# A change to a kernel

A Trainium2 kernel in raw Bass. Each change is traced through the code before it is run; then its result is given, and at the end why.

## The inputs

From the reference program:

~~~python
kernel_name = 'mk_seq_preln_d1_jaxref_r8_e2c8a8'
~~~

The reference program's inputs, by name, type and shape:

~~~text
L0_attn_x: float32 [8, 256, 128]
L0_attn_Wqkv: float32 [3072, 128]
L0_attn_bqkv: float32 [3072]
L0_attn_Wout: float32 [128, 1024]
L0_attn_bout: float32 [128]
L0_attn_rel_k_emb: float32 [129, 64]
L0_attn_rel_v_emb: float32 [129, 64]
L0_attn_alphas_raw: float32 [3, 16]
L0_ffn_base_w: float32 [128, 128]
L0_ffn_base_b: float32 [128]
L0_ffn_lora_A: float32 [128, 8]
L0_ffn_lora_B: float32 [8, 8, 128]
L0_ffn_router_w: float32 [8, 128]
L0_ffn_router_b: float32 [8]
~~~

## The kernel

This version passes the check below. Parts that the changes do not touch are left out, as marked.

~~~python
import numpy as np
import concourse.bass as bass
from concourse import mybir
from contextlib import ExitStack
def preln_attention_ffn(nc: bass.Bass, x_d, wqkv_d, bv_d, wout_d, bout_d, relk_d, relv_d, alphas_d,
                        wffn_d, bffn_d, lorab_d, out_d):
    f32, bf16 = mybir.dt.float32, mybir.dt.bfloat16
    ALU, ACT = mybir.AluOpType, mybir.ActivationFunctionType
    AX = mybir.AxisListType
    B, N, DIM = x_d.shape
    P = 128
    DH = relv_d.shape[1]
    VOCAB = relv_d.shape[0]
    MAXREL = (VOCAB - 1) // 2
    NP = wqkv_d.shape[0]
    H = 2 * NP
    ORDER = alphas_d.shape[1] // H
    TOPK = 32
    ROUNDS = TOPK // 8
    SCALE = DH ** -0.5
    E_ = 8
    R_ = lorab_d.shape[0] // E_
    SCALING = 16 / R_
    EPS = 1e-5
    T = N // P
    TILES = B * T
    HEADS = B * H
    BODY = 4
    ITS = HEADS // BODY
    LOW = -3.0e38
    WIN = 192
    EXT = 2 * P + MAXREL - 1
    EDGE0, EDGE1 = MAXREL - 1, P - 1
    FFN = DIM + E_ + R_
    LATE = P + 2 * ORDER
    xT_d = nc.dram_tensor("xT_scratch", (P, B * N), f32).ap()
    cols_d = nc.dram_tensor("cols_scratch", (P, NP * 4), f32).ap()
    late_d = nc.dram_tensor("late_scratch", (NP, LATE), f32).ap()
    band_d = [nc.dram_tensor(f"band_scratch{i}", (P, T * EXT), f32).ap() for i in range(BODY)]
    diag_d = [nc.dram_tensor(f"diag_scratch{i}", (P, T * 2 * P), f32).ap() for i in range(BODY)]
    ctx = ExitStack()
    with ctx:
        def sb(name, shape, dt=f32):
            return ctx.enter_context(nc.sbuf_tensor(name, shape, dt))
        def sem(name):
            return ctx.enter_context(nc.semaphore(name))
        ident = sb("ident", [P, P])
# ... lines 48 to 54 left out
        late_sb = sb("late_sb", [1, NP, LATE])
# ... lines 56 to 58 left out
        x_sb = sb("x_sb", [P, TILES, DIM])
        stats = sb("stats", [P, TILES, 6])
        mv = sb("mv", [P, TILES, 2])
        std = sb("std", [P, TILES])
        rstd = sb("rstd", [P, TILES])
        xn = sb("xn", [P, TILES, DIM])
        xnT = sb("xnT", [P, B * N])
# ... lines 66 to 73 left out
        skew = [sb(f"skew{i}", [P, T, N]) for i in range(BODY)]
# ... lines 75 to 92 left out
        res = sb("res", [P, HEADS, T, DH])
        wout = sb("wout", [P, NP, DIM])
        bout = sb("bout", [P, DIM])
        wffn = sb("wffn", [P, FFN])
        bffn = sb("bffn", [P, DIM + E_])
        lorab = sb("lorab", [E_ * R_, DIM])
        rcur = [sb(f"rcur{t}", [P, H, DH]) for t in range(T)]
        rT = [sb(f"rT{t}", [P, NP, P]) for t in range(T)]
        y_sb = x_sb
        agg = [sb(f"agg{t}", [P, 2]) for t in range(T)]
        yn = [sb(f"yn{t}", [P, DIM]) for t in range(T)]
        ynT = [sb(f"ynT{t}", [P, P]) for t in range(T)]
        base = [sb(f"base{t}", [P, FFN]) for t in range(T)]
        lmax = [sb(f"lmax{t}", [P, 1]) for t in range(T)]
        gate = [sb(f"gate{t}", [P, E_]) for t in range(T)]
        gsum = [sb(f"gsum{t}", [P, 2]) for t in range(T)]
        gbf = [sb(f"gbf{t}", [P, E_], bf16) for t in range(T)]
        z_sb = [sb(f"z_sb{t}", [P, P]) for t in range(T)]
        zT = [sb(f"zT{t}", [E_ * R_, P]) for t in range(T)]
        o_sb = [sb(f"o_sb{t}", [P, DIM]) for t in range(T)]
        def pb(name):
            return ctx.enter_context(nc.psum_tensor(name, [P, 512], f32))
        ps_s, ps_t, ps_g, ps_qk, ps_p, ps_v = (pb(n) for n in ("ps_s", "ps_t", "ps_g", "ps_qk", "ps_p", "ps_v"))
        ps_r = ctx.enter_context(nc.psum_tensor("ps_r", [P, T, 512], f32))
        ps_x, ps_e, ps_f = [ps_s, ps_qk], [ps_t, ps_g], [ps_p, ps_v]
        ps_y = [ps_r[:, t, 0:DIM] for t in range(T)]
        consts_in = sem("consts_in")
        x_in = sem("x_in")
        made = sem("made")
        scratch_zero = sem("scratch_zero")
        tables = sem("tables")
        alpha_exp = sem("alpha_exp")
        tables_out = sem("tables_out")
        dve_p = sem("dve_p")
        std_done = sem("std_done")
        xn_done = sem("xn_done")
        xnT_ready = sem("xnT_ready")
        xnT_saved = sem("xnT_saved")
        xT_out = sem("xT_out")
# ... lines 132 to 136 left out
        band_out = [sem(f"band_out{i}") for i in range(BODY)]
        skew_in = [sem(f"skew_in{i}") for i in range(BODY)]
        s_ready, s_saved = sem("s_ready"), sem("s_saved")
        s_added = sem("s_added")
# ... lines 141 to 152 left out
        summed = sem("summed")
        passed = sem("passed")
        xb_done = sem("xb_done")
        rcur_done = sem("rcur_done")
        rT_ready, rT_saved = sem("rT_ready"), sem("rT_saved")
        y_ready, y_done = sem("y_ready"), sem("y_done")
        y_stats = sem("y_stats")
        std2_done = sem("std2_done")
        yn_done, ynT_ready, ynT_saved = sem("yn_done"), sem("ynT_ready"), sem("ynT_saved")
        f_ready, f_saved = sem("f_ready"), sem("f_saved")
        lmax_done, gate_exp = sem("lmax_done"), sem("gate_exp")
        z_done, zT_ready, zT_saved = sem("z_done"), sem("zT_ready"), sem("zT_saved")
        l_ready, o_done = sem("l_ready"), sem("o_done")
        out_sent = [sem(f"out_sent{t}") for t in range(T)]
        block = ctx.enter_context(nc.Block())
        def sweep(eng, slot):
            for it in (-1, 0, 1):
                for s in range(BODY):
                    slot(it, s)
            with eng.Fori(2, ITS - 2) as it:
                for s in range(BODY):
                    slot(it, s)
            for it in (ITS - 2, ITS - 1, ITS):
                for s in range(BODY):
                    slot(it, s)
        def there(it, s):
            return not isinstance(it, int) or 0 <= BODY * it + s < HEADS
        def wait(eng, semaphore, each, it, s):
            if not isinstance(it, int) or BODY * it + s >= 0:
                eng.wait_ge(semaphore, it * (BODY * each) + (s + 1) * each)
        def wait_pair(eng, semaphore, each, it, s):
            if not isinstance(it, int) or BODY * it + s >= 0:
                eng.wait_ge(semaphore, it * (2 * each) + (s // 2 + 1) * each)
        def wait_dma(eng, ring, it, s):
            if not isinstance(it, int) or BODY * it + s >= 0:
                eng.wait_ge(ring[s % BODY], it * 16 + (s // BODY + 1) * 16)
        def wait_pair_dma(eng, ring, each, it, s):
            if not isinstance(it, int) or BODY * it + s >= 0:
                p = s // 2
                eng.wait_ge(ring[p % 2], it * each + (p // 2 + 1) * each)
        def batches(eng, body):
            body(0)
            with eng.Fori(1, B) as b:
                body(b)
        def reach(eng, semaphore, value):
            if not isinstance(value, int) or value > 0:
                eng.wait_ge(semaphore, value)
        def settle(eng):
            eng.sem_inc(passed)
        CONSTS = 13
        MADE = 7 + BODY
        @block.sync
        def _(sp):
            sp.dma_start(x_sb[:], x_d.rearrange("b (t p) d -> p (b t) d", p=P)).then_inc(x_in, 16)
            for dst, src in ((relk[0:DH, :], relk_d), (relk[DH:P, :], relk_d), (relv[:, 0, :], relv_d[0:P, :]), (relv[:, 1, :], relv_d[0:P, :]),
                             (relv0[:], relv_d[P:P + 1, :].to_broadcast([P, DH])),
# ... lines 209 to 212 left out
                             (bffn[:], bffn_d.to_broadcast([P, DIM + E_])), (lorab[:], lorab_d)):
                sp.dma_start(dst, src).then_inc(consts_in, 16)
            sp.wait_ge(made, MADE)
            for i in range(BODY):
                sp.dma_start(diag_d[i], zeros[:]).then_inc(scratch_zero, 16)
            sp.wait_ge(tables, 1)
            sp.dma_start(cols_d, colt[:].rearrange("p h c -> p (h c)")).then_inc(tables_out, 16)
            sp.dma_start(late_d.rearrange("h c -> (h c)").unsqueeze(0), late_sb[:].rearrange("p h c -> p (h c)")).then_inc(tables_out, 16)
            sp.wait_ge(xnT_saved, TILES // 4)
            sp.dma_start(xT_d, xnT[:]).then_inc(xT_out, 16)
            sp.wait_ge(xT_out, 16)
            sp.wait_ge(tables_out, 32)
            sp.wait_ge(scratch_zero, 16 * BODY)
            def load_pair(it, s):
                par = (s // 2) % 2
                pair = it * 2 + s // 2
                hp, b = pair % NP, pair // NP
                wait_pair(sp, v_ready, 1, it, s - 4)
                settle(sp)
                wait_pair(sp, qk_saved, 5, it, s - 4)
                settle(sp)
                sp.dma_start(w_sb[par][:], wqkv_d[bass.ds(hp, 1), :, 0:3 * P].rearrange("h p c -> p (h c)")
                             ).then_inc(pair_in[par], 16)
                sp.dma_start(cols[par][:], cols_d[:, bass.ds(hp * 4, 4)]).then_inc(pair_in[par], 16)
                sp.dma_start(xT[par][:], xT_d[:, bass.ds(b * N, N)]).then_inc(pair_in[par], 16)
            def load_late(it, s):
                par = (s // 2) % 2
                hp = (it * 2 + s // 2) % NP
                wait_pair(sp, v_biased, 1, it, s - 4)
                settle(sp)
                wait(sp, u_done, 1, it, s - 3)
                settle(sp)
                wait(sp, r3_saved, 1, it, s - 3)
                settle(sp)
                wait(sp, summed, 3, it, s - 3)
                settle(sp)
                sp.dma_start(late[par][:], late_d[bass.ds(hp, 1), :].to_broadcast([P, LATE])
                             ).then_inc(late_in[par], 16)
            load_pair(0, 0)
            def slot(it, s):
                if there(it, s + 2):
                    r = (s + 2) % BODY
                    wait_dma(sp, band_out, it, s + 2)
                    settle(sp)
                    wait(sp, s_added, 1, it, s + 2 - BODY)
                    src = bass.AP(band_d[r].tensor, P - 1, [[T * EXT - 1, P], [EXT, T], [1, WIN]])
                    dst = bass.AP(skew[r][:].tensor, 0, [[T * N, P], [N + MAXREL, T], [1, WIN]])
                    sp.dma_start(dst, src).then_inc(skew_in[r], 16)
                if there(it, s - 1):
                    r = (s - 1) % BODY
                    wait(sp, normed, T, it, s - 1)
                    settle(sp)
                    wait_dma(sp, diag_in, it, s - 1 - BODY)
                    src = a_sb[r][:].rearrange("p t n -> p (t n)")
                    src = bass.AP(src.tensor, 0, [[T * N, P], [N + MAXREL, T], [1, WIN]])
                    dst = bass.AP(diag_d[r].tensor, MAXREL, [[T * 2 * P, P], [WIN, T], [1, WIN]])
                    sp.dma_start(dst, src).then_inc(diag_out[r], 16)
                if s % 2 == 0 and there(it, s):
                    load_late(it, s)
                if s % 2 == 1 and there(it, s + 5):
                    load_pair(it, s + 5)
                if there(it, s - 1):
                    r = (s - 1) % BODY
                    wait_dma(sp, diag_out, it, s - 1)
                    settle(sp)
                    wait(sp, g_ready, 1, it, s - 1 - BODY)
                    src = bass.AP(diag_d[r].tensor, 1, [[T * 2 * P + 1, P], [2 * P, T], [1, P]])
                    sp.dma_start(diag[r][:, :, 1:P + 1], src).then_inc(diag_in[r], 16)
                if there(it, s + 3):
                    r = (s + 3) % BODY
                    wait(sp, band_saved, 5, it, s + 3)
                    settle(sp)
                    wait_dma(sp, skew_in, it, s + 3 - BODY)
                    sp.dma_start(band_d[r], band[r][:]).then_inc(band_out[r], 16)
            sweep(sp, slot)
            def send(b):
                for t in range(T):
                    reach(sp, o_done, b * T + (t + 1))
                    settle(sp)
                    sp.dma_start(out_d[bass.ds(b, 1), t * P:(t + 1) * P, :].rearrange("b p d -> p (b d)"),
                                 o_sb[t][:]).then_inc(out_sent[t], 16)
            batches(sp, send)
            for t in range(T):
                sp.wait_ge(out_sent[t], 16 * B)
        @block.gpsimd
        def _(pool):
            nc.gpsimd.memset(ones[:], 1.0).then_inc(made, 1)
            pool.wait_ge(made, 1)
            nc.gpsimd.affine_select(out=ident[:], in_=ones[:, 0:P], compare_op=ALU.is_equal, fill=0.0, base=0,
                                    pattern=[[-1, P]], channel_multiplier=1).then_inc(made, 1)
            for a, n, base in ((0, MAXREL, -MAXREL), (MAXREL, WIN, P - MAXREL)):
                nc.gpsimd.affine_select(out=left[:, a:a + n], in_=ones[:, 0:n], compare_op=ALU.is_ge, fill=0.0,
                                        base=base, pattern=[[-1, n]], channel_multiplier=1).then_inc(made, 1)
            nc.gpsimd.memset(v1[:], 0.0).then_inc(made, 1)
            nc.gpsimd.memset(v2[:], 0.0).then_inc(made, 1)
            for i in range(BODY):
                nc.gpsimd.memset(skew[i][:], 0.0).then_inc(made, 1)
            nc.gpsimd.memset(zeros[:], 0.0).then_inc(made, 1)
            pool.wait_ge(x_in, 16)
            pool.wait_ge(consts_in, 16 * CONSTS)
            pool.wait_ge(made, MADE)
            def slot(it, s):
                if there(it, s - 1):
# ... lines 316 to 341 left out
                if there(it, s - 3):
# ... lines 343 to 358 left out
                    nc.gpsimd.tensor_tensor(res[:, bass.ds(it * BODY + (s - 3), 1), :, :].rearrange("p k t d -> p (k t d)"),
                                            u1[:].rearrange(flat), u23[:].rearrange(flat), ALU.add).then_inc(summed, 1)
            sweep(pool, slot)
            pool.wait_ge(xn_done, TILES)
            nc.gpsimd.tensor_tensor(x_sb[:], x_sb[:], bout[:].unsqueeze(1).to_broadcast([P, TILES, DIM]),
                                    ALU.add).then_inc(xb_done, 1)
            pool.wait_ge(summed, 3 * HEADS)
            def gather(b):
                for t in range(T):
                    reach(pool, rT_ready, (b - 1) * (2 * T) + (2 * t + 2))
                    nc.gpsimd.tensor_copy(rcur[t][:], res[:, bass.ds(b * H, H), t, :]).then_inc(rcur_done, 1)
            batches(pool, gather)
        @block.scalar
        def _(act):
            act.wait_ge(consts_in, 16 * CONSTS)
            nc.scalar.activation(late_sb[:, :, P:LATE], al_sb[:].rearrange("p (h c) -> p h c", h=NP), ACT.Exp,
                                 scale=-1.0).then_inc(alpha_exp, 1)
            act.wait_ge(dve_p, 2 * TILES + 1)
            nc.scalar.activation(std[:], mv[:, :, 1], ACT.Sqrt).then_inc(std_done, 1)
            for g in range(TILES // 4):
                act.wait_ge(xnT_ready, g + 1)
                nc.scalar.copy(xnT[:, g * 4 * P:(g + 1) * 4 * P], ps_x[g % 2][:]).then_inc(xnT_saved, 1)
            def slot(it, s):
                def alpha(j):
                    c = P + (s % 2) * ORDER + j
                    return late[((s - 2) // 2) % 2][:, c:c + 1]
# ... lines 385 to 478 left out
            def save_res(b):
                for t in range(T):
                    for half in range(2):
                        reach(act, y_ready, (b - 1) * T + (t + 1))
                        act.wait_ge(rT_ready, b * (2 * T) + (2 * t + half + 1))
                        nc.scalar.copy(rT[t][:, half * NP // 2:(half + 1) * NP // 2, :].rearrange("p h n -> p (h n)"),
                                       ps_x[half][:]).then_inc(rT_saved, 1)
            batches(act, save_res)
            act.wait_ge(y_stats, 1)
            nc.scalar.activation(std[:], mv[:, :, 1], ACT.Sqrt).then_inc(std2_done, 1)
            def second(b):
                for t in range(T):
                    act.wait_ge(ynT_ready, b * T + (t + 1))
                    nc.scalar.copy(ynT[t][:], ps_e[t][:, 0:P]).then_inc(ynT_saved, 1)
                    act.wait_ge(lmax_done, b * T + (t + 1))
                    nc.scalar.activation(gate[t][:], base[t][:, DIM:DIM + E_], ACT.Exp, bias=lmax[t][:, 0:1],
                                         scale=1.0, accum_out=gsum[t][:, 0:1]).then_inc(gate_exp, 1)
                    act.wait_ge(zT_ready, b * T + (t + 1))
                    nc.scalar.mul(zT[t][:], ps_e[t][0:E_ * R_, P:2 * P], SCALING).then_inc(zT_saved, 1)
            batches(act, second)
        @block.vector
        def _(dve):
            steps = [0]
            def own(ins):
                steps[0] += 1
                ins.then_inc(dve_p, 1)
                dve.wait_ge(dve_p, steps[0])
            dve.wait_ge(x_in, 16)
            for i in range(TILES):
                own(nc.vector.bn_stats(stats[:, i, :], x_sb[:, i, :]))
                own(nc.vector.bn_aggr(mv[:, i, :], stats[:, i, :]))
            own(nc.vector.tensor_scalar(mv[:, :, 1], mv[:, :, 1], EPS, None, ALU.add))
            dve.wait_ge(consts_in, 16 * CONSTS)
            own(nc.vector.tensor_tensor(relv[:], relv[:], relv0[:].unsqueeze(1).to_broadcast([P, 2, DH]), ALU.subtract))
            own(nc.vector.tensor_copy(colt[:, :, 0], bqk[:, :, 0]))
# ... lines 514 to 522 left out
            own(nc.vector.reciprocal(late_sb[:, :, P:LATE], late_sb[:, :, P:LATE]))
            for t in range(T):
                last = nc.vector.memset(z_sb[t][:], 0.0)
            last.then_inc(tables, 1)
            dve.wait_ge(std_done, 1)
            own(nc.vector.reciprocal(rstd[:], std[:]))
            for i in range(TILES):
                nc.vector.tensor_scalar(xn[:, i, :], x_sb[:, i, :], mv[:, i, 0:1], rstd[:, i:i + 1],
                                        ALU.subtract, ALU.mult).then_inc(xn_done, 1)
            STEPS = T * (2 * ROUNDS - 1)
            def divide(it, s):
                wait(dve, normed, T, it, s - 2)
                wait(dve, masked, T, it, s)
                nc.vector.reciprocal(rinv[s % 2][:], rsum[s % 2][:]).then_inc(rinv_done, 1)
            def slot(it, s):
                if there(it, s - 1) and not there(it, s):
# ... lines 539 to 543 left out
                def own_step(i):
                    dve.wait_ge(top_step, i + 1)
# ... lines 546 to 574 left out
                for t in range(T):
                    own_step(step - T + t)
                    nc.vector.scalar_tensor_tensor(a_sb[r][:, t, :], s_sb[r][:, t, :],
                                                   m[:, t, TOPK - 1:TOPK], e_sb[par][:, t, :], ALU.is_ge, ALU.mult,
                                                   accum_out=rsum[par][:, t:t + 1]).then_inc(masked, 1)
            sweep(dve, slot)
            dve.wait_ge(xb_done, 1)
            base_steps = steps[0]
            def add_attention(b):
                for t in range(T):
                    i = b * T + t
                    dve.wait_ge(y_ready, b * T + (t + 1))
                    y = y_sb[:, bass.ds(i, 1), :].rearrange("p i d -> p (i d)")
                    nc.vector.tensor_tensor(y, ps_y[t], y, ALU.add).then_inc(y_done, 1)
                    dve.wait_ge(y_done, b * T + (t + 1))
                    settle(dve)
                    nc.vector.bn_stats(stats[:, t, :], y).then_inc(dve_p, 1)
                    dve.wait_ge(dve_p, b * (3 * T) + (base_steps + 3 * t + 1))
                    settle(dve)
                    nc.vector.bn_aggr(agg[t][:], stats[:, t, :]).then_inc(dve_p, 1)
                    dve.wait_ge(dve_p, b * (3 * T) + (base_steps + 3 * t + 2))
                    settle(dve)
                    nc.vector.tensor_copy(mv[:, bass.ds(i, 1), :].rearrange("p i d -> p (i d)"), agg[t][:]).then_inc(dve_p, 1)
                    dve.wait_ge(dve_p, b * (3 * T) + (base_steps + 3 * t + 3))
            batches(dve, add_attention)
            nc.vector.tensor_scalar(mv[:, :, 1], mv[:, :, 1], EPS, None, ALU.add).then_inc(y_stats, 1)
            dve.wait_ge(std2_done, 1)
            base2 = base_steps + 3 * TILES
            nc.vector.reciprocal(rstd[:], std[:]).then_inc(dve_p, 1)
            dve.wait_ge(dve_p, base2 + 1)
            def second(b):
                for t in range(T):
                    i = b * T + t
                    k0 = base2 + 1 + 3 * t
                    y = y_sb[:, bass.ds(i, 1), :].rearrange("p i d -> p (i d)")
                    nc.vector.tensor_scalar(yn[t][:], y, mv[:, bass.ds(i, 1), 0:1].rearrange("p i d -> p (i d)"),
                                            rstd[:, bass.ds(i, 1)], ALU.subtract, ALU.mult).then_inc(yn_done, 1)
                    dve.wait_ge(f_ready, b * T + (t + 1))
                    nc.vector.tensor_tensor(base[t][:, 0:DIM + E_], ps_f[t][:, 0:DIM + E_], bffn[:],
                                            ALU.add).then_inc(dve_p, 1)
                    nc.vector.tensor_copy(base[t][:, DIM + E_:FFN], ps_f[t][:, DIM + E_:FFN]).then_inc(dve_p, 1)
                    dve.wait_ge(dve_p, b * (3 * T) + (k0 + 2))
                    nc.vector.tensor_reduce(lmax[t][:], base[t][:, DIM:DIM + E_], AX.X, ALU.max, negate=True).then_inc(lmax_done, 1)
                    dve.wait_ge(gate_exp, b * T + (t + 1))
                    nc.vector.reciprocal(gsum[t][:, 1:2], gsum[t][:, 0:1]).then_inc(dve_p, 1)
                    dve.wait_ge(dve_p, b * (3 * T) + (k0 + 3))
                    nc.vector.tensor_scalar(gbf[t][:], gate[t][:], gsum[t][:, 1:2], None, ALU.mult).then_inc(f_saved, 1)
                    dve.wait_ge(f_saved, b * T + (t + 1))
                    nc.vector.tensor_tensor(z_sb[t][:, 0:E_ * R_].rearrange("p (e r) -> p e r", e=E_), gbf[t][:].unsqueeze(2).to_broadcast([P, E_, R_]),
                                            base[t][:, DIM + E_:FFN].unsqueeze(1).to_broadcast([P, E_, R_]),
                                            ALU.mult).then_inc(z_done, 1)
                    dve.wait_ge(l_ready, b * T + (t + 1))
                    nc.vector.tensor_tensor(base[t][:, 0:DIM], base[t][:, 0:DIM], y, ALU.add).then_inc(y_done, 1)
                    dve.wait_ge(y_done, b * T + (TILES + t + 1))
                    reach(dve, out_sent[t], b * 16)
                    nc.vector.tensor_tensor(o_sb[t][:], ps_y[t], base[t][:, 0:DIM],
                                            ALU.add).then_inc(o_done, 1)
            batches(dve, second)
        @block.tensor
        def _(pe):
            mm, transpose = nc.tensor.matmul, nc.tensor.transpose
            pe.wait_ge(made, MADE)
            for g in range(TILES // 4):
                pe.wait_ge(xn_done, 4 * (g + 1))
                if g >= 2:
                    pe.wait_ge(xnT_saved, g - 1)
# ... lines 641 to 645 left out
            def slot(it, s):
# ... lines 647 to 655 left out
                def reach_head(semaphore, j, c):
                    pe.wait_ge(semaphore, it * (T * BODY) + (T * j + c + 1))
# ... lines 658 to 722 left out
                if s % 2 == 0 and there(it, s + 2):
                    pair = ((s + 2) // 2) % 2
                    wait_pair(pe, v_saved, 1, it, s)
                    for c in range(T):
                        last = mm(ps_v[:, c * P:(c + 1) * P], xT[pair][:, c * P:(c + 1) * P],
                                  w_sb[pair][:, 2 * P:3 * P], start=True, stop=True)
                    last.then_inc(v_ready, 1)
            sweep(pe, slot)
            pe.wait_ge(r3_saved, HEADS)
            pe.wait_ge(s_saved, HEADS)
            pe.wait_ge(qk_saved, 5 * HEADS // 2)
            def project(b):
                for t in range(T):
                    pe.wait_ge(rcur_done, b * T + (t + 1))
                    for half in range(2):
                        reach(pe, rT_saved, b * (2 * T) + (2 * t + half - 1))
                        for i in range(NP // 2):
                            h = half * NP // 2 + i
                            last = transpose(ps_x[half][:, i * P:(i + 1) * P],
                                             rcur[t][:, 2 * h:2 * h + 2, :].rearrange("p a d -> p (a d)"), ident[:])
                        last.then_inc(rT_ready, 1)
                    pe.wait_ge(rT_saved, b * (2 * T) + (2 * t + 2))
                    reach(pe, y_done, (b - 1) * T + (t + 1))
                    for h in range(NP):
                        last = mm(ps_y[t], rT[t][:, h, :], wout[:, h, :],
                                  start=(h == 0), stop=(h == NP - 1))
                    last.then_inc(y_ready, 1)
            batches(pe, project)
            pe.wait_ge(y_done, TILES)
            def second(b):
                for t in range(T):
                    pe.wait_ge(yn_done, b * T + (t + 1))
                    transpose(ps_e[t][:, 0:P], yn[t][:], ident[:]).then_inc(ynT_ready, 1)
                    pe.wait_ge(ynT_saved, b * T + (t + 1))
                    mm(ps_f[t][:, 0:FFN], ynT[t][:], wffn[:], start=True, stop=True).then_inc(f_ready, 1)
                    pe.wait_ge(z_done, b * T + (t + 1))
                    transpose(ps_e[t][:, P:2 * P], z_sb[t][:], ident[:]).then_inc(zT_ready, 1)
                    pe.wait_ge(zT_saved, b * T + (t + 1))
                    mm(ps_y[t], zT[t][:], lorab[:], start=True, stop=True).then_inc(l_ready, 1)
            batches(pe, second)
def kernel(L0_attn_x, L0_attn_Wqkv, L0_attn_bqkv, L0_attn_Wout, L0_attn_bout, L0_attn_rel_k_emb,
# ... lines 764 to 790 left out
    for name, a in ins.items():
        a = np.ascontiguousarray(a)
        arrays[f"in_{name}"] = a
        args.append(nc.dram_tensor(f"in_{name}", a.shape, mybir.dt.from_np(a.dtype), kind="ExternalInput").ap())
    args.append(nc.dram_tensor("out_0", f["x"].shape, mybir.dt.float32, kind="ExternalOutput").ap())
# ... lines 796 to 799 left out
~~~

## The check

Each version is built for the chip and then run in the instruction-level simulator with its race detector on. The run must end, and the outputs must be finite and agree with the reference within bounds. A version can fail by a data race, a semaphore race, a deadlock, NaN or inf, wrong values, a read of memory that it has not written, or a refusal by the build. The simulator fills memory that was never written with NaN and refuses most reads of bytes that still belong to an earlier tile. The race detector takes semaphore waits and drains, with what follows from them, as order. Queue order serves between TensorE's matmuls and transposes, except in the row-tile case below; on another engine it does not order a compute instruction's write after an earlier compute instruction's read, whatever the distance. It also counts as data races, when nothing orders them, two engines on one PSUM bank and 32-partition quadrant, reads included; two matmuls from different row tiles of one tiling mode into one bank and quadrant; and two Pool instructions in which different Q7 cores both read or both write the same 16 partitions, the cores being counted from each operand's start partition. A wait on an engine's compute instruction covers its earlier compute instructions. Most reads of SBUF or PSUM bytes last written under another tensor's name are refused, padding included.

## Change 1, to the kernel above

~~~diff
--- before.py
+++ after.py
@@ -94,28 +94,25 @@
         wout = sb("wout", [P, NP, DIM])
         bout = sb("bout", [P, DIM])
         wffn = sb("wffn", [P, FFN])
-        bffn = sb("bffn", [P, DIM + E_])
-        lorab = sb("lorab", [E_ * R_, DIM])
+        bffn = sb("bffn", [P, FFN])
+        lorab = sb("lorab", [P, DIM])
         rcur = [sb(f"rcur{t}", [P, H, DH]) for t in range(T)]
         rT = [sb(f"rT{t}", [P, NP, P]) for t in range(T)]
-        y_sb = x_sb
-        agg = [sb(f"agg{t}", [P, 2]) for t in range(T)]
-        yn = [sb(f"yn{t}", [P, DIM]) for t in range(T)]
-        ynT = [sb(f"ynT{t}", [P, P]) for t in range(T)]
-        base = [sb(f"base{t}", [P, FFN]) for t in range(T)]
-        lmax = [sb(f"lmax{t}", [P, 1]) for t in range(T)]
-        gate = [sb(f"gate{t}", [P, E_]) for t in range(T)]
-        gsum = [sb(f"gsum{t}", [P, 2]) for t in range(T)]
-        gbf = [sb(f"gbf{t}", [P, E_], bf16) for t in range(T)]
-        z_sb = [sb(f"z_sb{t}", [P, P]) for t in range(T)]
-        zT = [sb(f"zT{t}", [E_ * R_, P]) for t in range(T)]
-        o_sb = [sb(f"o_sb{t}", [P, DIM]) for t in range(T)]
+        y_sb, yn, ynT, o_sb, zT = x_sb, xn, xnT, xn, rT[0]
+        z_sb = rcur[0][:].rearrange("p h (a r) -> p (h a) r", r=R_).rearrange("p (i e) r -> p i e r", e=E_)
+        ffn = res[:, 0:TILES * FFN // (T * DH), :, :].rearrange("p k t d -> p (k t d)").rearrange("p (i c) -> p i c", c=FFN)
+        lmax = sb("lmax", [P, TILES])
+        gate = sb("gate", [P, TILES, E_])
+        gsum = sb("gsum", [P, TILES])
+        ginv = sb("ginv", [P, TILES])
+        gbf = sb("gbf", [P, TILES, E_], bf16)
         def pb(name):
             return ctx.enter_context(nc.psum_tensor(name, [P, 512], f32))
         ps_s, ps_t, ps_g, ps_qk, ps_p, ps_v = (pb(n) for n in ("ps_s", "ps_t", "ps_g", "ps_qk", "ps_p", "ps_v"))
         ps_r = ctx.enter_context(nc.psum_tensor("ps_r", [P, T, 512], f32))
-        ps_x, ps_e, ps_f = [ps_s, ps_qk], [ps_t, ps_g], [ps_p, ps_v]
+        ps_x, ps_f = [ps_s, ps_qk], [ps_p, ps_v]
         ps_y = [ps_r[:, t, 0:DIM] for t in range(T)]
+        ps_l = [ps_r[:, 0, :], ps_r[:, 1, :], ps_t[:], ps_g[:]]
         consts_in = sem("consts_in")
         x_in = sem("x_in")
         made = sem("made")
@@ -163,7 +160,9 @@
         lmax_done, gate_exp = sem("lmax_done"), sem("gate_exp")
         z_done, zT_ready, zT_saved = sem("z_done"), sem("zT_ready"), sem("zT_saved")
         l_ready, o_done = sem("l_ready"), sem("o_done")
-        out_sent = [sem(f"out_sent{t}") for t in range(T)]
+        row_stats = sem("row_stats")
+        by_done = sem("by_done")
+        out_sent = sem("out_sent")
         block = ctx.enter_context(nc.Block())
         def sweep(eng, slot):
             for it in (-1, 0, 1):
@@ -199,8 +198,8 @@
                 eng.wait_ge(semaphore, value)
         def settle(eng):
             eng.sem_inc(passed)
-        CONSTS = 13
-        MADE = 7 + BODY
+        CONSTS = 14
+        MADE = 8 + BODY
         @block.sync
         def _(sp):
             sp.dma_start(x_sb[:], x_d.rearrange("b (t p) d -> p (b t) d", p=P)).then_inc(x_in, 16)
@@ -210,16 +209,18 @@
                              (bv_sb[:], bv_d), (al_sb[:], alphas_d),
                              (wout[:], wout_d.rearrange("(h p) n -> p h n", p=P)),
                              (bout[:], bout_d.to_broadcast([P, DIM])), (wffn[:], wffn_d),
-                             (bffn[:], bffn_d.to_broadcast([P, DIM + E_])), (lorab[:], lorab_d)):
+                             (bffn[:, 0:DIM + E_], bffn_d.to_broadcast([P, DIM + E_])),
+                             (lorab[0:E_ * R_, :], lorab_d), (lorab[E_ * R_:P, :], lorab_d)):
                 sp.dma_start(dst, src).then_inc(consts_in, 16)
             sp.wait_ge(made, MADE)
             for i in range(BODY):
                 sp.dma_start(diag_d[i], zeros[:]).then_inc(scratch_zero, 16)
+            G = B * N // (TILES // 4)
+            sp.wait_ge(xnT_saved, 1)
+            sp.dma_start(xT_d[:, 0:G], xnT[:, 0:G]).then_inc(xT_out, 16)
             sp.wait_ge(tables, 1)
             sp.dma_start(cols_d, colt[:].rearrange("p h c -> p (h c)")).then_inc(tables_out, 16)
             sp.dma_start(late_d.rearrange("h c -> (h c)").unsqueeze(0), late_sb[:].rearrange("p h c -> p (h c)")).then_inc(tables_out, 16)
-            sp.wait_ge(xnT_saved, TILES // 4)
-            sp.dma_start(xT_d, xnT[:]).then_inc(xT_out, 16)
             sp.wait_ge(xT_out, 16)
             sp.wait_ge(tables_out, 32)
             sp.wait_ge(scratch_zero, 16 * BODY)
@@ -249,15 +250,10 @@
                 sp.dma_start(late[par][:], late_d[bass.ds(hp, 1), :].to_broadcast([P, LATE])
                              ).then_inc(late_in[par], 16)
             load_pair(0, 0)
+            sp.wait_ge(xnT_saved, TILES // 4)
+            sp.dma_start(xT_d[:, G:B * N], xnT[:, G:B * N]).then_inc(xT_out, 16)
+            sp.wait_ge(xT_out, 32)
             def slot(it, s):
-                if there(it, s + 2):
-                    r = (s + 2) % BODY
-                    wait_dma(sp, band_out, it, s + 2)
-                    settle(sp)
-                    wait(sp, s_added, 1, it, s + 2 - BODY)
-                    src = bass.AP(band_d[r].tensor, P - 1, [[T * EXT - 1, P], [EXT, T], [1, WIN]])
-                    dst = bass.AP(skew[r][:].tensor, 0, [[T * N, P], [N + MAXREL, T], [1, WIN]])
-                    sp.dma_start(dst, src).then_inc(skew_in[r], 16)
                 if there(it, s - 1):
                     r = (s - 1) % BODY
                     wait(sp, normed, T, it, s - 1)
@@ -267,6 +263,14 @@
                     src = bass.AP(src.tensor, 0, [[T * N, P], [N + MAXREL, T], [1, WIN]])
                     dst = bass.AP(diag_d[r].tensor, MAXREL, [[T * 2 * P, P], [WIN, T], [1, WIN]])
                     sp.dma_start(dst, src).then_inc(diag_out[r], 16)
+                if there(it, s + 2):
+                    r = (s + 2) % BODY
+                    wait_dma(sp, band_out, it, s + 2)
+                    settle(sp)
+                    wait(sp, s_added, 1, it, s + 2 - BODY)
+                    src = bass.AP(band_d[r].tensor, P - 1, [[T * EXT - 1, P], [EXT, T], [1, WIN]])
+                    dst = bass.AP(skew[r][:].tensor, 0, [[T * N, P], [N + MAXREL, T], [1, WIN]])
+                    sp.dma_start(dst, src).then_inc(skew_in[r], 16)
                 if s % 2 == 0 and there(it, s):
                     load_late(it, s)
                 if s % 2 == 1 and there(it, s + 5):
@@ -285,15 +289,11 @@
                     wait_dma(sp, skew_in, it, s + 3 - BODY)
                     sp.dma_start(band_d[r], band[r][:]).then_inc(band_out[r], 16)
             sweep(sp, slot)
-            def send(b):
-                for t in range(T):
-                    reach(sp, o_done, b * T + (t + 1))
-                    settle(sp)
-                    sp.dma_start(out_d[bass.ds(b, 1), t * P:(t + 1) * P, :].rearrange("b p d -> p (b d)"),
-                                 o_sb[t][:]).then_inc(out_sent[t], 16)
-            batches(sp, send)
-            for t in range(T):
-                sp.wait_ge(out_sent[t], 16 * B)
+            for g in range(TILES // 4):
+                sp.wait_ge(o_done, g + 1)
+                sp.dma_start(out_d[2 * g:2 * g + 2].rearrange("b (t p) d -> p (b t) d", p=P),
+                             o_sb[:, 4 * g:4 * g + 4, :]).then_inc(out_sent, 16)
+            sp.wait_ge(out_sent, 16 * (TILES // 4))
         @block.gpsimd
         def _(pool):
             nc.gpsimd.memset(ones[:], 1.0).then_inc(made, 1)
@@ -303,6 +303,7 @@
             for a, n, base in ((0, MAXREL, -MAXREL), (MAXREL, WIN, P - MAXREL)):
                 nc.gpsimd.affine_select(out=left[:, a:a + n], in_=ones[:, 0:n], compare_op=ALU.is_ge, fill=0.0,
                                         base=base, pattern=[[-1, n]], channel_multiplier=1).then_inc(made, 1)
+            nc.gpsimd.memset(bffn[:, DIM + E_:FFN], 0.0).then_inc(made, 1)
             nc.gpsimd.memset(v1[:], 0.0).then_inc(made, 1)
             nc.gpsimd.memset(v2[:], 0.0).then_inc(made, 1)
             for i in range(BODY):
@@ -362,19 +363,18 @@
             pool.wait_ge(xn_done, TILES)
             nc.gpsimd.tensor_tensor(x_sb[:], x_sb[:], bout[:].unsqueeze(1).to_broadcast([P, TILES, DIM]),
                                     ALU.add).then_inc(xb_done, 1)
-            pool.wait_ge(summed, 3 * HEADS)
-            def gather(b):
-                for t in range(T):
-                    reach(pool, rT_ready, (b - 1) * (2 * T) + (2 * t + 2))
-                    nc.gpsimd.tensor_copy(rcur[t][:], res[:, bass.ds(b * H, H), t, :]).then_inc(rcur_done, 1)
-            batches(pool, gather)
+            for g in range(TILES // 4):
+                pool.wait_ge(f_saved, 2 * g + 2)
+                pool.wait_ge(y_done, TILES)
+                nc.gpsimd.tensor_tensor(y_sb[:, 4 * g:4 * g + 4, :], y_sb[:, 4 * g:4 * g + 4, :],
+                                        ffn[:, 4 * g:4 * g + 4, 0:DIM], ALU.add).then_inc(by_done, 1)
         @block.scalar
         def _(act):
+            act.wait_ge(row_stats, 2 * TILES + 1)
+            nc.scalar.activation(std[:], mv[:, :, 1], ACT.Sqrt).then_inc(std_done, 1)
             act.wait_ge(consts_in, 16 * CONSTS)
             nc.scalar.activation(late_sb[:, :, P:LATE], al_sb[:].rearrange("p (h c) -> p h c", h=NP), ACT.Exp,
                                  scale=-1.0).then_inc(alpha_exp, 1)
-            act.wait_ge(dve_p, 2 * TILES + 1)
-            nc.scalar.activation(std[:], mv[:, :, 1], ACT.Sqrt).then_inc(std_done, 1)
             for g in range(TILES // 4):
                 act.wait_ge(xnT_ready, g + 1)
                 nc.scalar.copy(xnT[:, g * 4 * P:(g + 1) * 4 * P], ps_x[g % 2][:]).then_inc(xnT_saved, 1)
@@ -486,16 +486,18 @@
             batches(act, save_res)
             act.wait_ge(y_stats, 1)
             nc.scalar.activation(std[:], mv[:, :, 1], ACT.Sqrt).then_inc(std2_done, 1)
-            def second(b):
-                for t in range(T):
-                    act.wait_ge(ynT_ready, b * T + (t + 1))
-                    nc.scalar.copy(ynT[t][:], ps_e[t][:, 0:P]).then_inc(ynT_saved, 1)
-                    act.wait_ge(lmax_done, b * T + (t + 1))
-                    nc.scalar.activation(gate[t][:], base[t][:, DIM:DIM + E_], ACT.Exp, bias=lmax[t][:, 0:1],
-                                         scale=1.0, accum_out=gsum[t][:, 0:1]).then_inc(gate_exp, 1)
-                    act.wait_ge(zT_ready, b * T + (t + 1))
-                    nc.scalar.mul(zT[t][:], ps_e[t][0:E_ * R_, P:2 * P], SCALING).then_inc(zT_saved, 1)
-            batches(act, second)
+            for g in range(TILES // 4):
+                act.wait_ge(ynT_ready, g + 1)
+                nc.scalar.copy(ynT[:, g * 4 * P:(g + 1) * 4 * P], ps_x[g % 2][:]).then_inc(ynT_saved, 1)
+            for h in range(2):
+                a = h * TILES // 2
+                act.wait_ge(lmax_done, h + 1)
+                nc.scalar.activation(gate[:, a:a + TILES // 2, :], gate[:, a:a + TILES // 2, :],
+                                     ACT.Exp).then_inc(gate_exp, 1)
+            for h in range(2):
+                act.wait_ge(zT_ready, h + 1)
+                nc.scalar.mul(zT[:, h * B // 2:(h + 1) * B // 2, :].rearrange("p b n -> p (b n)"), ps_x[h][:],
+                              SCALING).then_inc(zT_saved, 1)
         @block.vector
         def _(dve):
             steps = [0]
@@ -505,9 +507,17 @@
                 dve.wait_ge(dve_p, steps[0])
             dve.wait_ge(x_in, 16)
             for i in range(TILES):
-                own(nc.vector.bn_stats(stats[:, i, :], x_sb[:, i, :]))
-                own(nc.vector.bn_aggr(mv[:, i, :], stats[:, i, :]))
-            own(nc.vector.tensor_scalar(mv[:, :, 1], mv[:, :, 1], EPS, None, ALU.add))
+                nc.vector.bn_stats(stats[:, i, :], x_sb[:, i, :]).then_inc(row_stats, 1)
+            dve.wait_ge(row_stats, TILES)
+            for i in range(TILES):
+                nc.vector.bn_aggr(mv[:, i, :], stats[:, i, :]).then_inc(row_stats, 1)
+            dve.wait_ge(row_stats, 2 * TILES)
+            nc.vector.tensor_scalar(mv[:, :, 1], mv[:, :, 1], EPS, None, ALU.add).then_inc(row_stats, 1)
+            dve.wait_ge(std_done, 1)
+            own(nc.vector.reciprocal(rstd[:], std[:]))
+            for i in range(TILES):
+                nc.vector.tensor_scalar(xn[:, i, :], x_sb[:, i, :], mv[:, i, 0:1], rstd[:, i:i + 1],
+                                        ALU.subtract, ALU.mult).then_inc(xn_done, 1)
             dve.wait_ge(consts_in, 16 * CONSTS)
             own(nc.vector.tensor_tensor(relv[:], relv[:], relv0[:].unsqueeze(1).to_broadcast([P, 2, DH]), ALU.subtract))
             own(nc.vector.tensor_copy(colt[:, :, 0], bqk[:, :, 0]))
@@ -520,15 +530,7 @@
                                         relv0[0:1, :].unsqueeze(1).to_broadcast([1, NP, DH]), ALU.add))
             dve.wait_ge(alpha_exp, 1)
             own(nc.vector.tensor_scalar(late_sb[:, :, P:LATE], late_sb[:, :, P:LATE], 1.0, None, ALU.add))
-            own(nc.vector.reciprocal(late_sb[:, :, P:LATE], late_sb[:, :, P:LATE]))
-            for t in range(T):
-                last = nc.vector.memset(z_sb[t][:], 0.0)
-            last.then_inc(tables, 1)
-            dve.wait_ge(std_done, 1)
-            own(nc.vector.reciprocal(rstd[:], std[:]))
-            for i in range(TILES):
-                nc.vector.tensor_scalar(xn[:, i, :], x_sb[:, i, :], mv[:, i, 0:1], rstd[:, i:i + 1],
-                                        ALU.subtract, ALU.mult).then_inc(xn_done, 1)
+            nc.vector.reciprocal(late_sb[:, :, P:LATE], late_sb[:, :, P:LATE]).then_inc(tables, 1)
             STEPS = T * (2 * ROUNDS - 1)
             def divide(it, s):
                 wait(dve, normed, T, it, s - 2)
@@ -579,57 +581,61 @@
                                                    accum_out=rsum[par][:, t:t + 1]).then_inc(masked, 1)
             sweep(dve, slot)
             dve.wait_ge(xb_done, 1)
-            base_steps = steps[0]
-            def add_attention(b):
-                for t in range(T):
-                    i = b * T + t
-                    dve.wait_ge(y_ready, b * T + (t + 1))
-                    y = y_sb[:, bass.ds(i, 1), :].rearrange("p i d -> p (i d)")
-                    nc.vector.tensor_tensor(y, ps_y[t], y, ALU.add).then_inc(y_done, 1)
-                    dve.wait_ge(y_done, b * T + (t + 1))
-                    settle(dve)
-                    nc.vector.bn_stats(stats[:, t, :], y).then_inc(dve_p, 1)
-                    dve.wait_ge(dve_p, b * (3 * T) + (base_steps + 3 * t + 1))
-                    settle(dve)
-                    nc.vector.bn_aggr(agg[t][:], stats[:, t, :]).then_inc(dve_p, 1)
-                    dve.wait_ge(dve_p, b * (3 * T) + (base_steps + 3 * t + 2))
-                    settle(dve)
-                    nc.vector.tensor_copy(mv[:, bass.ds(i, 1), :].rearrange("p i d -> p (i d)"), agg[t][:]).then_inc(dve_p, 1)
-                    dve.wait_ge(dve_p, b * (3 * T) + (base_steps + 3 * t + 3))
-            batches(dve, add_attention)
+            dve.wait_ge(summed, 3 * HEADS)
+            n0 = 2 * TILES + 1
+            for i in range(TILES + 4):
+                if i < TILES:
+                    b, t = divmod(i, T)
+                    if i >= T:
+                        dve.wait_ge(rT_ready, 2 * (i - T) + 2)
+                    nc.vector.tensor_copy(rcur[t][:], res[:, b * H:(b + 1) * H, t, :]).then_inc(rcur_done, 1)
+                if 0 <= i - 2 < TILES:
+                    j = i - 2
+                    dve.wait_ge(y_ready, j + 1)
+                    nc.vector.tensor_tensor(y_sb[:, j, :], ps_y[j % T], y_sb[:, j, :], ALU.add).then_inc(y_done, 1)
+                if 0 <= i - 3 < TILES:
+                    j = i - 3
+                    dve.wait_ge(y_done, j + 1)
+                    nc.vector.bn_stats(stats[:, j, :], y_sb[:, j, :]).then_inc(row_stats, 1)
+                if 0 <= i - 4 < TILES:
+                    j = i - 4
+                    dve.wait_ge(row_stats, n0 + min(2 * j + 1, 2 * TILES))
+                    nc.vector.bn_aggr(mv[:, j, :], stats[:, j, :]).then_inc(row_stats, 1)
+            dve.wait_ge(row_stats, n0 + 2 * TILES)
             nc.vector.tensor_scalar(mv[:, :, 1], mv[:, :, 1], EPS, None, ALU.add).then_inc(y_stats, 1)
             dve.wait_ge(std2_done, 1)
-            base2 = base_steps + 3 * TILES
-            nc.vector.reciprocal(rstd[:], std[:]).then_inc(dve_p, 1)
-            dve.wait_ge(dve_p, base2 + 1)
-            def second(b):
-                for t in range(T):
-                    i = b * T + t
-                    k0 = base2 + 1 + 3 * t
-                    y = y_sb[:, bass.ds(i, 1), :].rearrange("p i d -> p (i d)")
-                    nc.vector.tensor_scalar(yn[t][:], y, mv[:, bass.ds(i, 1), 0:1].rearrange("p i d -> p (i d)"),
-                                            rstd[:, bass.ds(i, 1)], ALU.subtract, ALU.mult).then_inc(yn_done, 1)
-                    dve.wait_ge(f_ready, b * T + (t + 1))
-                    nc.vector.tensor_tensor(base[t][:, 0:DIM + E_], ps_f[t][:, 0:DIM + E_], bffn[:],
-                                            ALU.add).then_inc(dve_p, 1)
-                    nc.vector.tensor_copy(base[t][:, DIM + E_:FFN], ps_f[t][:, DIM + E_:FFN]).then_inc(dve_p, 1)
-                    dve.wait_ge(dve_p, b * (3 * T) + (k0 + 2))
-                    nc.vector.tensor_reduce(lmax[t][:], base[t][:, DIM:DIM + E_], AX.X, ALU.max, negate=True).then_inc(lmax_done, 1)
-                    dve.wait_ge(gate_exp, b * T + (t + 1))
-                    nc.vector.reciprocal(gsum[t][:, 1:2], gsum[t][:, 0:1]).then_inc(dve_p, 1)
-                    dve.wait_ge(dve_p, b * (3 * T) + (k0 + 3))
-                    nc.vector.tensor_scalar(gbf[t][:], gate[t][:], gsum[t][:, 1:2], None, ALU.mult).then_inc(f_saved, 1)
-                    dve.wait_ge(f_saved, b * T + (t + 1))
-                    nc.vector.tensor_tensor(z_sb[t][:, 0:E_ * R_].rearrange("p (e r) -> p e r", e=E_), gbf[t][:].unsqueeze(2).to_broadcast([P, E_, R_]),
-                                            base[t][:, DIM + E_:FFN].unsqueeze(1).to_broadcast([P, E_, R_]),
-                                            ALU.mult).then_inc(z_done, 1)
-                    dve.wait_ge(l_ready, b * T + (t + 1))
-                    nc.vector.tensor_tensor(base[t][:, 0:DIM], base[t][:, 0:DIM], y, ALU.add).then_inc(y_done, 1)
-                    dve.wait_ge(y_done, b * T + (TILES + t + 1))
-                    reach(dve, out_sent[t], b * 16)
-                    nc.vector.tensor_tensor(o_sb[t][:], ps_y[t], base[t][:, 0:DIM],
-                                            ALU.add).then_inc(o_done, 1)
-            batches(dve, second)
+            own(nc.vector.reciprocal(rstd[:], std[:]))
+            for i in range(TILES):
+                nc.vector.tensor_scalar(yn[:, i, :], y_sb[:, i, :], mv[:, i, 0:1], rstd[:, i:i + 1],
+                                        ALU.subtract, ALU.mult).then_inc(yn_done, 1)
+            for b in range(B):
+                dve.wait_ge(f_ready, b + 1)
+                nc.vector.tensor_tensor(ffn[:, T * b:T * (b + 1), :],
+                                        ps_f[b % 2][:, 0:T * FFN].rearrange("p (t c) -> p t c", t=T),
+                                        bffn[:].unsqueeze(1).to_broadcast([P, T, FFN]), ALU.add).then_inc(f_saved, 1)
+                if b % (B // 2) == B // 2 - 1:
+                    h = b // (B // 2)
+                    i = slice(h * TILES // 2, (h + 1) * TILES // 2)
+                    dve.wait_ge(f_saved, b + 1)
+                    own(nc.vector.tensor_reduce(lmax[:, i], ffn[:, i, DIM:DIM + E_], AX.X, ALU.max))
+                    nc.vector.tensor_tensor(gate[:, i, :], ffn[:, i, DIM:DIM + E_],
+                                            lmax[:, i].unsqueeze(2).to_broadcast([P, TILES // 2, E_]),
+                                            ALU.subtract).then_inc(lmax_done, 1)
+            for h in range(2):
+                i = slice(h * TILES // 2, (h + 1) * TILES // 2)
+                dve.wait_ge(gate_exp, h + 1)
+                own(nc.vector.tensor_reduce(gsum[:, i], gate[:, i, :], AX.X, ALU.add))
+                own(nc.vector.reciprocal(ginv[:, i], gsum[:, i]))
+                own(nc.vector.tensor_tensor(gbf[:, i, :], gate[:, i, :],
+                                            ginv[:, i].unsqueeze(2).to_broadcast([P, TILES // 2, E_]), ALU.mult))
+                nc.vector.tensor_tensor(z_sb[:, i, :, :], gbf[:, i, :].unsqueeze(3).to_broadcast([P, TILES // 2, E_, R_]),
+                                        ffn[:, i, DIM + E_:FFN].unsqueeze(2).to_broadcast([P, TILES // 2, E_, R_]),
+                                        ALU.mult).then_inc(z_done, 1)
+            for g in range(TILES // 4):
+                dve.wait_ge(l_ready, g + 1)
+                dve.wait_ge(by_done, g + 1)
+                nc.vector.tensor_tensor(o_sb[:, 4 * g:4 * g + 4, :], ps_l[g].rearrange("p (i d) -> p i d", d=DIM),
+                                        y_sb[:, 4 * g:4 * g + 4, :], ALU.add).then_inc(o_done, 1)
         @block.tensor
         def _(pe):
             mm, transpose = nc.tensor.matmul, nc.tensor.transpose
@@ -731,35 +737,71 @@
             pe.wait_ge(r3_saved, HEADS)
             pe.wait_ge(s_saved, HEADS)
             pe.wait_ge(qk_saved, 5 * HEADS // 2)
-            def project(b):
+            def gathered(b, t):
+                i = b * T + t
+                pe.wait_ge(rcur_done, i + 1)
+                for half in range(2):
+                    reach(pe, rT_saved, 2 * i + half - 1)
+                    for k in range(NP // 2):
+                        h = half * NP // 2 + k
+                        last = transpose(ps_x[half][:, k * P:(k + 1) * P],
+                                         rcur[t][:, 2 * h:2 * h + 2, :].rearrange("p a d -> p (a d)"), ident[:])
+                    last.then_inc(rT_ready, 1)
+            def project(b, t):
+                i = b * T + t
+                pe.wait_ge(rT_saved, 2 * i + 2)
+                reach(pe, y_done, i - T + 1)
+                for h in range(NP):
+                    last = mm(ps_y[t], rT[t][:, h, :], wout[:, h, :], start=(h == 0), stop=(h == NP - 1))
+                last.then_inc(y_ready, 1)
+            def layer(b):
+                pe.wait_ge(ynT_saved, b // 2 + 1)
+                if b >= 2:
+                    pe.wait_ge(f_saved, b - 1)
                 for t in range(T):
-                    pe.wait_ge(rcur_done, b * T + (t + 1))
-                    for half in range(2):
-                        reach(pe, rT_saved, b * (2 * T) + (2 * t + half - 1))
-                        for i in range(NP // 2):
-                            h = half * NP // 2 + i
-                            last = transpose(ps_x[half][:, i * P:(i + 1) * P],
-                                             rcur[t][:, 2 * h:2 * h + 2, :].rearrange("p a d -> p (a d)"), ident[:])
-                        last.then_inc(rT_ready, 1)
-                    pe.wait_ge(rT_saved, b * (2 * T) + (2 * t + 2))
-                    reach(pe, y_done, (b - 1) * T + (t + 1))
-                    for h in range(NP):
-                        last = mm(ps_y[t], rT[t][:, h, :], wout[:, h, :],
-                                  start=(h == 0), stop=(h == NP - 1))
-                    last.then_inc(y_ready, 1)
-            batches(pe, project)
-            pe.wait_ge(y_done, TILES)
-            def second(b):
-                for t in range(T):
-                    pe.wait_ge(yn_done, b * T + (t + 1))
-                    transpose(ps_e[t][:, 0:P], yn[t][:], ident[:]).then_inc(ynT_ready, 1)
-                    pe.wait_ge(ynT_saved, b * T + (t + 1))
-                    mm(ps_f[t][:, 0:FFN], ynT[t][:], wffn[:], start=True, stop=True).then_inc(f_ready, 1)
-                    pe.wait_ge(z_done, b * T + (t + 1))
-                    transpose(ps_e[t][:, P:2 * P], z_sb[t][:], ident[:]).then_inc(zT_ready, 1)
-                    pe.wait_ge(zT_saved, b * T + (t + 1))
-                    mm(ps_y[t], zT[t][:], lorab[:], start=True, stop=True).then_inc(l_ready, 1)
-            batches(pe, second)
+                    i = b * T + t
+                    last = mm(ps_f[b % 2][:, t * FFN:(t + 1) * FFN], ynT[:, i * P:(i + 1) * P], wffn[:],
+                              start=True, stop=True)
+                last.then_inc(f_ready, 1)
+            gathered(0, 0)
+            gathered(0, 1)
+            project(0, 0)
+            def batch(b):
+                gathered(b, 0)
+                project(b - 1, 1)
+                gathered(b, 1)
+                project(b, 0)
+            batch(1)
+            with pe.Fori(2, B) as b:
+                batch(b)
+            project(B - 1, 1)
+            for g in range(TILES // 4):
+                pe.wait_ge(yn_done, 4 * (g + 1))
+                if g >= 2:
+                    pe.wait_ge(ynT_saved, g - 1)
+                for i in range(4):
+                    last = transpose(ps_x[g % 2][:, i * P:(i + 1) * P], yn[:, 4 * g + i, :], ident[:])
+                last.then_inc(ynT_ready, 1)
+                if g:
+                    layer(2 * g - 2)
+                    layer(2 * g - 1)
+            layer(B - 2)
+            layer(B - 1)
+            for h in range(2):
+                pe.wait_ge(z_done, h + 1)
+                for k in range(B // 2):
+                    b = h * B // 2 + k
+                    last = transpose(ps_x[h][:, k * P:(k + 1) * P],
+                                     z_sb[:, T * b:T * (b + 1), :, :].rearrange("p t e r -> p (t e r)"), ident[:])
+                last.then_inc(zT_ready, 1)
+            for g in range(TILES // 4):
+                pe.wait_ge(zT_saved, g // 2 + 1)
+                for b in (2 * g, 2 * g + 1):
+                    for t in range(T):
+                        c = ((b - 2 * g) * T + t) * DIM
+                        last = mm(ps_l[g][:, c:c + DIM], zT[t * E_ * R_:(t + 1) * E_ * R_, b, :],
+                                  lorab[t * E_ * R_:(t + 1) * E_ * R_, :], start=True, stop=True)
+                last.then_inc(l_ready, 1)
 def kernel(L0_attn_x, L0_attn_Wqkv, L0_attn_bqkv, L0_attn_Wout, L0_attn_bout, L0_attn_rel_k_emb,
            L0_attn_rel_v_emb, L0_attn_alphas_raw, L0_ffn_base_w, L0_ffn_base_b, L0_ffn_lora_A, L0_ffn_lora_B,
            L0_ffn_router_w, L0_ffn_router_b):
~~~

### Trace

1. Hunks in order.
- Buffers: `bffn` grows to FFN columns, `lorab` to P rows. `yn`, `o_sb` alias `xn`; `ynT` aliases `xnT`; `zT` aliases `rT[0]`; `z_sb` views `rcur[0]`; `ffn` views `res`. New `lmax`, `gate`, `gsum`, `ginv`, `gbf`; `ps_l` has four banks.
- Semaphores: new `row_stats`, `by_done`, a single `out_sent`. CONSTS 14, MADE 8 + BODY.
- SP: `lorab` loaded twice, `xT_d` store split at G, skew DMA moved after the diag store, output in four DMAs.
- Pool: memset of the `bffn` tail, gather removed, `y += ffn`.
- ACT: Sqrt first, batched second phase.
- DVE: stats on `row_stats`, pipelined gather/add/stats loop, batched gating.
- PE: `gathered`/`project` interleaved, `layer`, z transposes, LoRA matmuls on two partition ranges.

2. Sizes. `WIN = 192` with `N + MAXREL` steps, `ps_e` having two entries indexed by t, and `out_d[2 * g:2 * g + 2]` covering four tiles give T = 2, N = 256. The kernel name suggests R_ = 8 (SCALING 2), so E_·R_ = 64. `ps_x[half]` of 512 columns holds NP/2 transposes, so NP = 8, H = 16. `xT_d` is [P, B·N] by 128×128 transposes, so DIM = 128 and FFN = 144. `ps_l` has four entries and `zT` = `rT[0]` is indexed by b over NP, so B = 8, TILES = 16. `z_sb`: H·DH = 1024 = 16·8·8 with DH = 64. `ffn`: 16·144/128 = 18 heads of `res`, 2304 values = 16·144. G = 2048/4 = 512.

3. Constants. One more DMA makes 14; one more memset makes 12. The `lorab` and `bffn` head DMAs and the tail memset cover every byte. DVE reads the tail after `tables`, `sweep` and `xb_done`, and Pool signals `xb_done` after waiting `made` ≥ MADE. That read is ordered.

4. SP prologue. `load_pair(0, 0)` has b = 0 and reads `xT_d[:, 0:256]`, inside 0:512, after `xT_out` ≥ 16. At that wait only one DMA has been issued on `xT_out`, so 16 is unambiguous. The second store is issued after it, and `xT_out` ≥ 32 precedes the sweep. `tables` now comes from the last DVE reciprocal, covering earlier DVE table writes. No cycle arises: `xn` needs `std_done`, which needs only `row_stats` 33. The two swapped DMA blocks keep their own waits; whether the new order can block depends on the Pool, ACT, PE and DVE `slot` bodies, which are left out.

5. `row_stats` in the pipelined loop, n0 = 33. Increments: i = 3: stats0 → 34. i = 4: stats1 → 35, wait 33 + 1 = 34, aggr0 → 36. i = 5: stats2 → 37, wait 33 + 3 = 36, which is aggr0 and covers stats1. i = 6: stats3 → 39 (aggr1 was 38), wait 38 covers stats2 at 37. In general stats j gives 33 + 2j for j ≥ 1 and the wait is 34 + 2j. At j = 15: stats15 is at i = 18; before it stats0..14 and aggr0..13 make 29, so it gives 63, aggr14 gives 64, and i = 19 waits 33 + 31 = 64. aggr15 gives 65 = n0 + 32. All waits are met and cover their producers. The rewrite of `mv` follows the first-phase `xn` reads through `own` waits on later DVE instructions.

6. Gather and project. DVE copy i waits `rT_ready` ≥ 2(i − 2) + 2, the transposes that read `rcur[t]` of tile i − 2. PE order: g0, g1, p0, g2, p1, g3, p2, and so on. DVE order: c0, c1, c2, add0, c3, add1. ACT save of tile i waits `y_ready` ≥ (b − 1)·2 + t + 1 = i − 1, that is p(i − 2), which PE issues before g(i). g2 waits `rT_saved` 3 and 4 (tile 1 saves); p1 waits 4; p2 waits `y_done` 1, from add0, which needs only p0. No cycle. ACT reading `ps_x[0]` and PE writing `ps_x[1]` use different banks, and `ps_y[0]`, `ps_y[1]` are different banks of `ps_r`.

7. `ynT` path. Transposes into `ps_x[g % 2]` at g = 0 follow `yn_done` 4, downstream of add15, p15 and `rT_saved` 32. g ≥ 2 waits `ynT_saved` ≥ g − 1. `layer(b)` waits `ynT_saved` b//2 + 1 and `f_saved` b − 1 for bank reuse. Two matmuls of 144 columns fill 288 of 512, both with K = 128, so one row tile. Is `layer(2)` blocked? It needs `f_saved` 1, which DVE gives after all 16 `yn` writes, none of which need PE. `ffn` overwrites `res` on DVE after its own copies, ordered by later waits on `row_stats`.

8. Gating. `lmax` goes through `own`, `gate` through `lmax_done`, Exp in place through `gate_exp`. `z_sb` overwrites `rcur[0]` after the PE reads, by the `y_ready` chain. The z transposes into `ps_x[h]` follow `layer(6)`, which waited `ynT_saved` ≥ 4. `zT` overwrites `rT[0]` after `zT_ready`, a later PE instruction than the `project` matmuls. Pool's `y += ffn` waits `f_saved` 2g + 2, a DVE count later than the `yn` reads of `y_sb`.

9. LoRA matmuls. For g = 0: b = 0, t = 0 gives c = 0, operands `zT[0:64, 0, :]`, `lorab[0:64, :]`; t = 1 gives c = 128, operands `zT[64:128, 0, :]`, `lorab[64:128, :]`; b = 1 gives c = 256 and 384. Each has K = 64, M = 128, so the output spans all four quadrants of `ps_l[0]`, one bank. The Trainium skill, "TensorE: Matmul & The Clock Gate", says the row tile position follows the start partition of the operands, and that matmuls in different row groups run concurrently. So t = 0 is row tile 0 and t = 1 is row tile 64, in the same 64×128 tiling mode. Is there a wait between them? The only wait is `pe.wait_ge(zT_saved, g // 2 + 1)` before the b loop, and `then_inc(l_ready, 1)` sits on the last matmul only. The Trainium skill, "PSUM — Partial Sum Buffer", states that different row tiles may not access one bank at once, that software must synchronize them, and that disjoint columns do not help. The check counts exactly this pair as a data race, and queue order does not serve across row tiles. The pair occurs on every schedule, first at g = 0, b = 0.

10. Remainder. The DVE add reads `ps_l[g]` after `l_ready` g + 1 while PE writes another bank. `o_sb` overwrites `xn` after the PE transposes, by `l_ready`. The output DMAs wait `o_done`, and the final wait is the full 64. Operands starting at partition 64 are a legal tile position.

11. Weighing. Counts, aliases and waits in steps 3 to 8 close on printed lines; the moved skew DMA cannot be judged fully without the hidden slots. The fault in step 9 is certain: consecutive matmuls from row tiles 0 and 64 write `ps_l[0]` with no semaphore between them. The forecast is a data race of the PSUM bank kind at the first LoRA matmul pair.

Verdict before the run: it fails with a data race (chance of passing: 5 in 100).

### Result

The version failed with a data race.

~~~text
PsumBankConflict: PSUM bank conflict (core 0): PE WRITE(ps_r) and the earlier PE WRITE(ps_r) both use PSUM bank 6, partitions 0-31, and nothing orders them: the earlier instruction is PE instruction #3641 and engine PE is only synchronized with PE instructions through #3636. PSUM collision: two Tensor Engine matmuls from different row tiles (stationary operands at SBUF partitions 0 and 64, tiling mode 64x128) write the same PSUM bank quadrant (partitions 0-127 and 0-127) without ordering. The PE array runs different row tiles of one tiling mode concurrently; on trn2 this is NRT error 1004 (PSUM_COLLISION) at 4 or more fp32 columns per matmul and silently wrong sums at 1-2 columns.
Prior Instruction I-4715 :  PE Matmult wait:S[zT_saved]>=1 out=[dt.float32@ps_r_set:[[1024, 128], [1, 128]]] in=[dt.float32@lorab_set:[[128, 64], [1, 128]], dt.float32@rT0_set:[[1024, 64], [1, 128]]] start_tensor_calc=True stop_tensor_calc=True tile_size=(64, 128) tile_position=(0, 0) 
Current Instruction I-4716 :  PE Matmult out=[dt.float32@ps_r_set+128:[[1024, 128], [1, 128]]] in=[dt.float32@lorab_set+8192:[[128, 64], [1, 128]], dt.float32@rT0_set+65536:[[1024, 64], [1, 128]]] start_tensor_calc=True stop_tensor_calc=True tile_size=(64, 128) tile_position=(64, 0) 
~~~

## Trying a fix

Step 9 found this fault. I-4715 and I-4716 are its t = 0 and t = 1 matmuls for g = 0, b = 0, at tile positions (0, 0) and (64, 0) in mode 64x128, and bank 6 is `ps_l[0]`. A repair can order the two row tiles within each bank.

~~~diff
--- before.py
+++ after.py
@@ -633,5 +633,5 @@
                                         ALU.mult).then_inc(z_done, 1)
             for g in range(TILES // 4):
-                dve.wait_ge(l_ready, g + 1)
+                dve.wait_ge(l_ready, T * (g + 1))
                 dve.wait_ge(by_done, g + 1)
                 nc.vector.tensor_tensor(o_sb[:, 4 * g:4 * g + 4, :], ps_l[g].rearrange("p (i d) -> p i d", d=DIM),
@@ -797,10 +797,12 @@
             for g in range(TILES // 4):
                 pe.wait_ge(zT_saved, g // 2 + 1)
-                for b in (2 * g, 2 * g + 1):
-                    for t in range(T):
+                for t in range(T):
+                    if t:
+                        pe.wait_ge(l_ready, T * g + t)
+                    for b in (2 * g, 2 * g + 1):
                         c = ((b - 2 * g) * T + t) * DIM
                         last = mm(ps_l[g][:, c:c + DIM], zT[t * E_ * R_:(t + 1) * E_ * R_, b, :],
                                   lorab[t * E_ * R_:(t + 1) * E_ * R_, :], start=True, stop=True)
-                last.then_inc(l_ready, 1)
+                    last.then_inc(l_ready, 1)
 def kernel(L0_attn_x, L0_attn_Wqkv, L0_attn_bqkv, L0_attn_Wout, L0_attn_bout, L0_attn_rel_k_emb,
            L0_attn_rel_v_emb, L0_attn_alphas_raw, L0_ffn_base_w, L0_ffn_base_b, L0_ffn_lora_A, L0_ffn_lora_B,
~~~

Each bank now takes both t = 0 matmuls, then PE waits for their increment before the two t = 1 matmuls. The next g starts in another bank. `l_ready` rises by two per bank, PE waits 1, 3, 5, 7 and DVE waits 2, 4, 6, 8, so neither side can stall on the count. Columns and operands are unchanged. The remaining risk is a fault in the final adds or output DMAs, which the first failure could have hidden. Chance of passing: 88 in 100.

The patched version passed the check.

The pass confirms that `l_ready` orders the two row tiles within each `ps_l` bank and that the new counts complete; the patched version was not run on a chip. The patch cures the fault. It gives up the overlap of row tiles 0 and 64 within one bank. Ordering the row tiles within each bank is not the only repair: one bank per row tile would also serve, but the DVE adds and their waits would then need regrouping.

## Why change 1 failed

The rule comes from the Trainium skill, "PSUM — Partial Sum Buffer": different row tiles may not access one bank at once, and software must synchronize them.

Before the change each `zT[t]` was a tensor of its own starting at partition 0, and `lorab` was used from partition 0 only. Every LoRA matmul was therefore in row tile 0, where queue order serves.

The same page reports error 1004 at four or more fp32 columns per matmul, and these write 128, so a run of the failing version on a chip can be expected to raise it too.

The trace in hindsight. Step 9 decided it and holds. Step 2 took R_ = 8 from the kernel name, a guess; the message's `tile_size=(64, 128)` confirms `E_ * R_` = 64, and its `ps_r_set+128` offset agrees with DIM = 128. Step 4 left the reordered skew DMA open because the `slot` bodies are left out. The failing run reached the final matmuls, which need every head of the sweep, and the patched version ran to the end, so the new order did not block; that settles the doubt for the simulator only.

To carry over. When a change stacks two K < 128 matmuls on different partition ranges of their operands, list the PSUM bank and 32-partition quadrants each one writes. Different row tiles of one tiling mode that write one bank and quadrant need a semaphore wait or an explicit drain between them, or else different banks; disjoint columns of one bank do not suffice.
